# A change to a kernel

A Trainium2 kernel in raw Bass. Each change is traced through the code before it is run; then its result is given, and at the end why.

## The inputs

The reference program's inputs, by name, type and shape:

~~~text
x: float32 [8, 128, 256]
ctx_2048: float32 [8, 128, 256]
L0_attn_W_in: float32 [768, 256]
L0_attn_b_in: float32 [768]
L0_attn_W_out: float32 [256, 256]
L0_attn_b_out: float32 [256]
L0_xattn_W_fc: float32 [256, 256]
L0_xattn_b_fc: float32 [256]
L0_xattn_W_q: float32 [256, 256]
L0_xattn_b_q: float32 [256]
L0_xattn_W_k: float32 [256, 256]
L0_xattn_b_k: float32 [256]
L0_xattn_W_v: float32 [256, 256, 1, 1]
L0_xattn_b_v: float32 [256]
L0_ffn_gate_weight: float32 [64, 256]
L0_ffn_gate_up_weights: float32 [64, 256, 192]
L0_ffn_down_weights: float32 [64, 96, 256]
L1_attn_Wq: float32 [256, 256]
L1_attn_bq: float32 [256]
L1_attn_Wk: float32 [256, 256]
L1_attn_bk: float32 [256]
L1_attn_Wv: float32 [256, 256]
L1_attn_bv: float32 [256]
L1_attn_Wg: float32 [256, 256]
L1_attn_bg: float32 [256]
L1_attn_Wo: float32 [256, 256]
L1_attn_bo: float32 [256]
L1_xattn_Wq: float32 [512, 256]
L1_xattn_Wk: float32 [256, 64]
L1_xattn_Wv: float32 [256, 64]
L1_xattn_Wsk: float32 [256, 64]
L1_xattn_Wsv: float32 [256, 64]
L1_xattn_Wo: float32 [256, 256]
L1_ffn_router_weight: float32 [8, 256]
L1_ffn_gate_up_proj: float32 [8, 352, 256]
L1_ffn_down_proj: float32 [8, 256, 176]
L1_ffn_sh_gate_w: float32 [704, 256]
L1_ffn_sh_up_w: float32 [704, 256]
L1_ffn_sh_down_w: float32 [256, 704]
L1_ffn_shared_gate_w: float32 [1, 256]
~~~

## The kernel

This version passes the check below. Parts that the changes do not touch are left out, as marked.

~~~python
from contextlib import ExitStack
import numpy as np
import concourse.bass as bass
from concourse import mybir
F32 = mybir.dt.float32
F32R = mybir.dt.float32r
BF16 = mybir.dt.bfloat16
ALU = mybir.AluOpType
ACT = mybir.ActivationFunctionType
AX = mybir.AxisListType
P = 128
B = 8
T = B * P
D = 256
C = D // P
VW = 32
DH0, H0 = 16, 16
DH1, KV1, G1 = 8, 8, 4
HALF = 512
# ... lines 20 to 30 left out
def build(nc, a, out):
    ctx = ExitStack()
    with ctx:
        def sb(name, shape, dt=F32):
            return ctx.enter_context(nc.sbuf_tensor(name, shape, dt))
        sems = {}
        def S(name):
            if name not in sems:
                sems[name] = ctx.enter_context(nc.semaphore(name))
            return sems[name]
        loads = {}
        def const(layer, name, dt=F32):
            src = a[name]
# ... lines 44 to 48 left out
        def weight(layer, name):
            src = a[f"{layer}_{name}"]
# ... lines 51 to 59 left out
        W = {}
        XT = const("A", "x_t")
        hmask = const("A", "head_mask")
        causal = const("A2", "causal_bf16", BF16)
        ident16 = const("A2", "ident_bf16", BF16)
        ident = const("A2", "ident")
        X = const("A2", "x_rows")
        CTXT = const("B", "ctx_t")
# ... lines 68 to 75 left out
        assert filled["DE"] <= arena.shape[1]
        loads["D"].append((braw, a["D_brow"]))
# ... lines 78 to 89 stand in the diff
        vE = [sb(f"vE{u}", [P, 3 * KV1 * VW]) for u in range(3)]
        mcol = [sb(f"mcol{u}", [P, 32]) for u in range(2)]
# ... lines 92 to 95 left out
        pT = [sb(f"pT{u}", [P, 1024]) for u in range(2)]
        mx = [sb(f"mx{u}", [P, 8]) for u in range(2)]
        for u in range(2):
            loads["A"].append((v[u], a["A_ones_v"]))
        v3 = [x[:, :].rearrange("p (h w) -> p h w", w=VW)[:, :, 0:DH0] for x in v]
        oT = sb("oT", [P, 2, HALF])
# ... lines 102 to 108 stand in the diff
        agg = [sb(f"agg{u}", [P, 2]) for u in range(2)]
        newton8 = sb("newton8", [P, 5, 8])
        stats8 = sb("stats8", [P, B, 6])
        agg8 = sb("agg8", [P, B, 2])
# ... lines 113 to 119 stand in the diff
        rn = pT[0][:, 0:512]
        re = pT[0][:, 512:1024]
        f = [sb(f"f{u}", [P, 2 * D]) for u in range(2)]
        eg = [supT[u][:, :, :].rearrange("p c q -> p (c q)") for u in range(2)]
# ... lines 124 to 150 left out
        NW = 4
# ... lines 152 to 159 left out
        zero16 = sb("zero16", [P, HALF], BF16)
        ysb = e
        zsb = pT
# ... lines 163 to 169 stand in the diff
        Y = ps[:, 0:4, :]
        GU = [[ps[:, 4 + 2 * t + s, :] for s in range(2)] for t in range(2)]
        def tok(b):
            return bass.ds(b * P, P)
        def bc(ap, axis, n):
            x = ap.unsqueeze(axis)
# ... lines 176 to 188 stand in the diff
            return (L == "F") * per_block * BLOCKS["C"] + n
        EARLY = 5
        BEFORE = {"B": "A", "C": "B", "D": "C", "E": "D", "F": "E"}
        NEXT_IS_MOE = ("B", "E")
        def loaded(eng, layer):
            eng.wait_ge(S(f"{layer}_loaded"), 16 * len(loads[layer]))
        def settle(eng):
            eng.sem_inc(S("settled"), 1)
        def before_done(eng, L):
# ... lines 198 to 226 stand in the diff
            return n if 0 <= n < B else None
# ... lines 228 to 234 left out
        def moe_loads(sp, L):
# ... lines 236 to 238 left out
            def token_weights(x, k):
                runs = P // RUN[L]
                src = combine[L][bass.ds(x * runs, runs)]
                sp.dma_start(wbc[k][:, :], bc(src, 1, RUN[L])).then_inc(S(f"m_t{k}"), 16)
# ... lines 243 to 264 left out
            if L == "C":
                for M in ("D", "E"):
                    for t, src in loads[M]:
                        sp.dma_start(t[tuple(slice(None) for _ in t.shape)], src).then_inc(S(f"{M}_loaded"), 16)
            def refill(j, k):
                done = (j - 1) * (2 * NW) + 2 * k + 2
                sp.wait_ge(S("m_wl"), nm(L, 2, done))
                settle(sp)
                weights(j * NW + k, k)
                sp.wait_ge(S("m_a2"), nm(L, 2, done))
# ... lines 275 to 279 left out
            for k in range(BLOCKS[L] % NW):
# ... lines 281 to 296 stand in the diff
            load_weights("A")
            load_weights("A2")
            load_weights("B")
            moe_loads(sp, "C")
            def spread_queries(b):
                for t in range(2):
                    if b > 0:
                        sp.wait_ge(S("E_qma") if t else S("E_qm"), 4 * b if t else 2 * b)
                    for n, part, have in ((0, qh, "E_qh"), (2, qh, "E_qh"), (1, ql, "E_ql")):
                        sp.wait_ge(S(have), b + 1)
# ... lines 307 to 340 left out
            for h in range(2):
                sp.wait_ge(S("xn"), nb("F", 4 * h + 4))
# ... lines 343 to 345 left out
        def pe_T(pe, dst, w, src):
            for c in range(C):
                for k in range(C):
                    mm = pe.matmul(dst[:, c * P:(c + 1) * P], w[:, k, c * P:(c + 1) * P], src[:, k, :],
                                   start=(k == 0), stop=(k == C - 1))
            return mm
        def pe_rows(pe, dst, w, src):
# ... lines 353 to 482 stand in the diff
                if b > 0:
                    pe.wait_ge(S("D_rb"), 2 * b)
                    pe.wait_ge(S("D_ra"), b)
                    pe.wait_ge(S("D_v"), b)
                for n, w in enumerate(("wqk", "wgv")):
                    pe.matmul(ps[:, n, :], ones33[:, :], brow[:, n * HALF:(n + 1) * HALF], start=True, stop=False)
                    for k in range(C):
                        mm = pe.matmul(ps[:, n, :], XT[:, k, tok(b)], W["D", w][:, k, :], start=False, stop=(k == C - 1))
                    mm.then_inc(S("D_qkps" if n == 0 else "D_gvps"), 1)
            def sums(b):
# ... lines 493 to 502 left out
                for n, rows in enumerate((P // 2, P)):
                    for c in range(C):
                        for r in range(2):
                            k0, v0 = D + c * P + r * 64, c * D + r * P
                            mm = pe.matmul(ps[64 * r:64 * r + 64, 3, (n * C + c) * P:(n * C + c + 1) * P],
                                           f[u][0:rows, k0:k0 + 64], v[u][0:rows, v0:v0 + P], start=True, stop=True,
                                           tile_position=(0, 64 * r), skip_group_check=True)
# ... lines 510 to 543 left out
            def out_T(b):
                pe.wait_ge(S("E_an"), 2 * b + 2)
                for k in range(C):
                    mm = pe.transpose(MB[:, k * P:(k + 1) * P], an[:, k * P:(k + 1) * P], ident[:, :])
                mm.then_inc(S("E_atr"), 1)
            def out_project(b):
                pe.wait_ge(S("E_at"), b + 1)
                pe_rows(pe, MB[:, D:2 * D], W["E", "wo"], aT).then_inc(S("y"), 1)
            def x_T(b):
                pe.wait_ge(S("xn"), nb("E", b + 1))
                for k in range(C):
                    mm = pe.transpose(MB[:, k * P:(k + 1) * P], X[:, b, k * P:(k + 1) * P], ident[:, :])
                mm.then_inc(S("xtr"), 1)
# ... lines 557 to 677 left out
            def out_rows(b, r):
                pe.wait_ge(S("E_ot"), 2 * b + r + 1)
                if r == 0:
                    pe.wait_ge(S("xt"), nb("E", b + 1))
                else:
                    pe.wait_ge(S("E_an"), 2 * b + 1)
                for j in range(G1):
                    mm = pe.transpose(MB[:, j * P:(j + 1) * P], oT[:, r, (j % 2 * 2 + j // 2) * P:(j % 2 * 2 + j // 2 + 1) * P], ident[:, :])
                mm.then_inc(S("E_otr"), 1)
# ... lines 687 to 747 left out
        def pe_logits(pe, L, batches):
            w = 16 if L == "E" else E0
            for b in batches:
                pe.wait_ge(S("xt"), nb(L, b + 2))
                for c in range(C):
                    mm = pe.matmul(ps[:, 0, b * w:(b + 1) * w], XT[:, c, b * P:(b + 1) * P], W[L, "wr"][:, c, :],
                                   start=(c == 0), stop=(c == C - 1))
                mm.then_inc(S(f"{L}_lgps"), 1)
# ... lines 756 to 763 left out
        def pe_moe(pe, L):
# ... lines 765 to 806 left out
            for b in range(B):
                if b % 4 == 0:
                    pe.wait_ge(S("m_yt"), (L == "F") * 2 * C + b // 2 + 2)
# ... lines 810 to 813 left out
            if L == "C":
                for b in range(B):
                    pe.wait_ge(S("xn"), nb(L, b + 1))
                    for c in range(C):
                        mm = pe.transpose(ps[:, 2 * c + b // 4, (b % 4) * P:(b % 4 + 1) * P],
                                          X[:, b, c * P:(c + 1) * P], ident[:, :])
# ... lines 820 to 827 stand in the diff
            pe_moe(pe, "F")
        def act_x(act, L, b, bank):
# ... lines 830 to 889 stand in the diff
                act.wait_ge(S("D_gvps"), b + 1)
# ... lines 891 to 893 left out
                act.activation(eg[b % 2][:, :], ps[:, 1, 0:D], ACT.Exp, scale=-1.0).then_inc(S("D_eg"), 1)
                act.activation(v3[b % 2], ps[:, 1, D:2 * D].rearrange("p (h w) -> p h w", w=DH0), ACT.Copy)\
                   .then_inc(S("D_v"), 1)
            def exponentials(b):
# ... lines 898 to 900 left out
                act.activation(rn[:, :], rr[:, :], ACT.Relu, scale=-1.0).then_inc(S("D_rn"), 1)
                act.wait_ge(S("D_rn"), b + 1)
                act.activation(re[:, :], rn[:, :], ACT.Exp, scale=-1.0).then_inc(S("D_re"), 1)
# ... lines 904 to 924 left out
            def out_T(b):
                act.wait_ge(S("E_atr"), b + 1)
                act.activation(aT[:, :, :].rearrange("p c q -> p (c q)"), MB[:, 0:D], ACT.Copy)\
                   .then_inc(S("E_at"), 1)
# ... lines 929 to 959 left out
            def exps(b, k):
                n = b * STEPS + k
                act.wait_ge(S("E_sts"), n + 1)
                if n >= 8:
                    act.wait_ge(S("E_pv"), (n - 8) // 6 + 1)
                act.activation(PRING[n % 8], TRING[n % 3], ACT.Exp, scale=scale).then_inc(S("E_exp"), 1)
            def outputs(b, r):
                act.wait_ge(S("E_pv"), 2 * b + r + 1)
                if b > 0:
                    act.wait_ge(S("E_otr"), 2 * b - 1 + r)
                act.activation(oT[:, r, :].rearrange("p (x h q) -> p h x q", x=4, h=2),
                               OBK.rearrange("p (h x q) -> p h x q", x=4, h=2), ACT.Copy).then_inc(S("E_ot"), 1)
# ... lines 972 to 1043 left out
        def act_moe(act, L):
# ... lines 1045 to 1065 left out
            if L == "C":
                for h in range(2):
                    act.wait_ge(S("xtr"), nb(L, 4 * h + 4))
                    for c in range(C):
                        act.activation(XT[:, c, h * HALF:(h + 1) * HALF], ps[:, 2 * c + h, :], ACT.Copy)\
# ... lines 1071 to 1077 stand in the diff
            act_router(act, "E")
            act_moe(act, "F")
        def dve_stats(dve, L, b, u):
            dve.wait_ge(S("z"), nb(L, b + 2))
            dve.bn_stats(stats[:, :], z[u][:, :]).then_inc(S("stats"), 1)
# ... lines 1083 to 1157 stand in the diff
                rb3 = rb[:, :].rearrange("p (n two) -> p n two", two=2)
                dve.wait_ge(S("D_qkps"), b + 1)
                dve.tensor_tensor(ra[:, :], ps[:, 0, :], W["D", "cos"][:, :], ALU.mult).then_inc(S("D_ra"), 1)
                dve.tensor_tensor(rb3[:, :, 0], qk3[:, :, 1], W["D", "sin_lo"][:, :], ALU.mult).then_inc(S("D_rb"), 1)
                dve.tensor_tensor(rb3[:, :, 1], qk3[:, :, 0], W["D", "sin_hi"][:, :], ALU.mult).then_inc(S("D_rb"), 1)
# ... lines 1163 to 1166 left out
                dve.tensor_tensor(rr[:, :], ra[:, :], rb[:, :], ALU.add).then_inc(S("D_rr"), 1)
# ... lines 1168 to 1195 left out
            def residual(b):
                dve.wait_ge(S("y"), nb("E", b + 1))
                dve.tensor_tensor(z[b % 2][:, :], MB[:, D:2 * D], X[:, b, :], ALU.add).then_inc(S("z"), 1)
                dve_stats(dve, "E", b, b % 2)
            def normalized(L, b):
                u = b % 2
                dve.wait_ge(S("rstd"), nb(L, b + 1))
                dve.tensor_scalar(X[:, b, :], z[u][:, :], agg[u][:, 0:1], rstd[u][:, :], ALU.subtract, ALU.mult)\
                    .then_inc(S("xn"), 1)
# ... lines 1205 to 1359 left out
        def dve_moe(dve, L):
# ... lines 1361 to 1382 left out
            for h in range(2):
# ... lines 1384 to 1391 left out
                for b in range(4 * h, 4 * h + 4):
                    dve.wait_ge(S("stats"), nb(L, b + 1))
                    dve.bn_aggr(agg8[:, b, :], stats8[:, b, :]).then_inc(S("agg"), 1)
            for b in range(B):
                dve.wait_ge(S("agg"), nb(L, b + 1))
                dve.wait_ge(S("rstd"), nb(L, b // 4 * 4 + 4))
                dve.tensor_scalar(X[:, b, :], zsb[b // 4][:, (b % 4) * D:(b % 4 + 1) * D], agg8[:, b, 0:1],
                                  rstd8[:, b:b + 1], ALU.subtract, ALU.mult).then_inc(S("xn"), 1)
# ... lines 1400 to 1406 stand in the diff
            dve_router(dve, "E")
            dve_moe(dve, "F")
        def newton(pool, L, b, n, var, tmp, y):
            st = S("newton")
            v_, p_, t0, t1, t2 = (tmp[:, k] for k in range(5))
# ... lines 1412 to 1420 left out
            then(pool.tensor_scalar(t2, t1, -0.5, 1.5, ALU.mult, ALU.add), 5)
            pool.tensor_tensor(y, t2, p_, ALU.mult).then_inc(S("rstd"), n)
        def pool_rstd(pool, L, b, u):
# ... lines 1424 to 1468 stand in the diff
                    pool.dma_start(shared[u][96:KR, :], a["E_qrow"].bitcast(F32R)).then_inc(S("alibi_rows"), 16)
                    for t in range(2):
# ... lines 1471 to 1493 left out
        def pool_moe(pool, L):
# ... lines 1495 to 1524 left out
            for h in range(2):
# ... lines 1526 to 1539 stand in the diff
def constants():
    def bf16(x):
        return (np.ascontiguousarray(x, np.float32).view(np.uint32) >> 16).astype(np.uint16)
# ... lines 1543 to 1549 stand in the diff
        return np.where((delta >= 0) & (delta < width), np.float32(0), big)
    early, late, every = np.arange(64), 64 + np.arange(64), np.arange(P)
# ... lines 1552 to 1560 left out
    def ones_col(heads, at):
        row = np.zeros((heads, VW), np.float32)
# ... lines 1563 to 1577 left out
    for row in (-slope[:, None] * pos, slope[:, None] + 0 * pos):
        row = row.astype(np.float32).reshape(KV1, 2, 2, 2, 64).transpose(0, 3, 2, 1, 4).reshape(-1)
# ... lines 1580 to 1600 left out
        head, (e, u), tail = w.shape[:at], w.shape[at:at + 2], w.shape[at + 2:]
# ... lines 1602 to 1604 left out
        nb = BLOCKS[layer]
# ... lines 1606 to 1628 left out
    turn = np.arange(D).reshape(2, 2, 64).transpose(1, 0, 2).reshape(-1)
# ... lines 1630 to 1656 left out
~~~

## The check

Each version is built for the chip and then run in the instruction-level simulator with its race detector on. The run must end, and the outputs must be finite and agree with the reference within bounds. A version can fail by a data race, a semaphore race, a deadlock, NaN or inf, wrong values, a read of memory that it has not written, or a refusal by the build. The simulator fills memory that was never written with NaN and refuses most reads of bytes that still belong to an earlier tile. The race detector takes semaphore waits and drains, with what follows from them, as order. Queue order serves between TensorE's matmuls and transposes, except in the row-tile case below; on another engine it does not order a compute instruction's write after an earlier compute instruction's read, whatever the distance. It also counts as data races, when nothing orders them, two engines on one PSUM bank and 32-partition quadrant, reads included; two matmuls from different row tiles of one tiling mode into one bank and quadrant; and two Pool instructions in which different Q7 cores both read or both write the same 16 partitions, the cores being counted from each operand's start partition. A wait on an engine's compute instruction covers its earlier compute instructions. Most reads of SBUF or PSUM bytes last written under another tensor's name are refused, padding included.

## Change 1, to the kernel above

~~~diff
--- before.py
+++ after.py
@@ -78,12 +78,12 @@
         gmask = const("E", "group_mask")
         smask = [const("E", f"smask{h}_bf16", BF16) for h in range(2)]
         tmask = [const("E", f"tmask{h}_bf16", BF16) for h in range(2)]
-        xs = [sb(f"xs{u}", [P, C, P]) for u in range(2)]
-        cs = [sb(f"cs{u}", [P, C, P]) for u in range(2)]
-        refT = [sb(f"refT{u}", [P, C, P]) for u in range(2)]
+        refT = [sb(f"refT{u}", [P, C, P]) for u in range(3)]
         supT = [sb(f"supT{u}", [P, C, P]) for u in range(2)]
         qT = [sb(f"qT{u}", [P, C, P]) for u in range(2)]
         kbd = [sb(f"kbd{u}", [P, C, 8, P]) for u in range(2)]
+        k2 = [m[:, 0, 0:2 * C, :].rearrange("p (c s) k -> p c s k", c=C) for m in kbd]
+        bk2 = [sb(f"bk2{L}", [P, C, 2]) for L in "AB"]
         shared = [sb(f"shared{u}", [P, KV1 * G1 * P], F32R) for u in range(3)]
         qm = [m[:, :].rearrange("p (g h q) -> p g h q", g=KV1, h=2) for m in shared]
         kT = [[sb(f"kT{u}{t}", [P, 2 * P], F32R) for t in range(2)] for u in range(3)]
@@ -102,7 +102,7 @@
         rden = sb("rden", [P, 2, 16])
         an = sb("an", [P, D])
         aT = sb("aT", [P, C, P])
-        xb = sb("xb", [P, D])
+        xb = [sb(f"xb{u}", [P, D]) for u in range(2)]
         z1 = sb("zsum", [P, D])
         z = [sb(f"z{u}", [P, D]) for u in range(2)]
         stats = sb("stats", [P, 6])
@@ -113,7 +113,6 @@
         rstd8 = sb("rstd8", [P, B])
         rstd = [sb(f"rstd{u}", [P, 1]) for u in range(2)]
         minus_half = sb("minus_half", [P, 4])
-        xn = [sb(f"xn{u}", [P, D]) for u in range(2)]
         ra = e[0][:, 512:1024]
         rb = e[1][:, 0:512]
         rr = e[1][:, 512:1024]
@@ -163,7 +162,7 @@
         combine = {L: nc.dram_tensor(f"combine_{L}", [BLOCKS[L] * P // RUN[L], T], F32).ap() for L in "CF"}
         shared_row = nc.dram_tensor("shared_row", [1, T], F32).ap()
         ps = ctx.enter_context(nc.psum_tensor("ps", [P, 8, HALF], F32))
-        SLOT = [ps[:, 2 * s:2 * s + 2, :] for s in range(2)]
+        SC = ps[:, 0:4, :].rearrange("p r (c s k) -> p r c s k", c=C, s=2)
         PT = [ps[:, 4 + s, :] for s in range(2)]
         OB = ps[:, 6, :]
         MB = ps[:, 7, :]
@@ -176,13 +175,9 @@
             shape = list(x.shape)
             shape[axis] = n
             return x.to_broadcast(shape)
-        ATTN = ("A", "B", "D", "E")
-        UNITS = {"A": 2, "B": 2}
         ORDER = "ABCDEF"
         def nb(L, n):
             return ORDER.index(L) * B + n
-        def nu(L, n):
-            return sum(UNITS[M] * B for M in ORDER[:ORDER.index(L)] if M in UNITS) + n
         def nh(L, n):
             return (L == "F") * 2 * BLOCKS["C"] + n
         def nm(L, per_block, n):
@@ -198,29 +193,11 @@
             if L in BEFORE:
                 p = BEFORE[L]
                 eng.wait_ge(S("xt"), nb(L, 1))
-                if L == "F":
-                    eng.wait_ge(S("xn"), nb("F", 0))
-                else:
-                    eng.wait_ge(S("xrow"), nb(L, 2))
+                eng.wait_ge(S("xn"), nb(L, 0))
                 if p in NEXT_IS_MOE:
                     eng.wait_ge(S(f"{p}_cT"), 2 if p == "B" else 1)
-        def two_layers(eng, part, turn_L, turn_M, L, M):
-            def turn(fn, x, i, s, *have):
-                fn(s, *((x, i - k) if h else None for k, h in enumerate(have)))
-            def loop(fn, x):
-                with eng.Fori(0, B // 2 - 1) as j:
-                    turn(fn, x, j * 2 + 2, 0, True, True, True)
-                    turn(fn, x, j * 2 + 3, 1, True, True, True)
-            x = part(eng, L)
-            turn(turn_L, x, 0, 0, True, False, False)
-            turn(turn_L, x, 1, 1, True, True, False)
-            loop(turn_L, x)
-            y = part(eng, M)
-            turn_L(0, (y, 0), (x, B - 1), (x, B - 2))
-            turn_M(1, (y, 1), (y, 0), (x, B - 1))
-            loop(turn_M, y)
-            turn(turn_M, y, B, 0, False, True, True)
-            turn(turn_M, y, B + 1, 1, False, False, True)
+        def item(t):
+            return ("A", t) if 0 <= t < B else ("B", t - B) if B <= t < 2 * B else (None, None)
         def first(i):
             return isinstance(i, int) and i == 0
         def at(n):
@@ -281,16 +258,8 @@
                 refill(BLOCKS[L] // NW, k)
         @block.sync
         def _(sp):
-            sp.sem_inc(S("sub"), 2)
             sp.sem_inc(S("z"), 1)
-            sp.sem_inc(S("trb"), 2)
-            sp.sem_inc(S("pca"), 1)
-            sp.sem_inc(S("pcb"), 1)
-            sp.sem_inc(S("pv"), 2)
             sp.sem_inc(S("xt"), 1)
-            sp.sem_inc(S("xrow"), 2)
-            for L in "AB":
-                sp.sem_inc(S(f"{L}_vps"), 2)
             def load_weights(L):
                 for t, src in loads[L]:
                     sp.dma_start(t[tuple(slice(None) for _ in t.shape)], src).then_inc(S(f"{L}_loaded"), 16)
@@ -353,130 +322,127 @@
             for k in range(C):
                 mm = pe.matmul(dst, src[:, k, :], w[:, k, :], start=(k == 0), stop=(k == C - 1))
             return mm
-        def pe_attention(pe, L):
-            U = UNITS[L]
-            loaded(pe, L)
-            def slot(s, n):
-                return SLOT[(1 - s + n) % 2]
-            def project(i, s):
-                pe.wait_ge(S(f"{L}_xs"), i + 1)
-                if L == "B" or not first(i):
-                    pe.wait_ge(S("sub"), nu(L, i * 2 + 1))
-                sl = SLOT[(s + 1) % 2]
+        def pe_self_cross(pe):
+            def context(i):
+                L, b = item(i)
+                if i == B:
+                    loaded(pe, "B")
+                pe.wait_ge(S("xt"), nb("A", b + 2))
+                pe.wait_ge(S("pc"), 4 * i - 4)
+                pe_T(pe, PT[1][:, 0:D], W["B", "wfc"], XT[:, :, tok(b)])
+                pe_T(pe, PT[1][:, D:2 * D], W["B", "wfc"], CTXT[:, :, tok(b)]).then_inc(S("fcps"), 1)
+            def project(i):
+                L, b = item(i)
                 if L == "A":
-                    pe_T(pe, sl[:, 0, 0:D], W[L, "wq"], xs[s])
-                    pe_T(pe, sl[:, 0, D:2 * D], W[L, "wk"], xs[s]).then_inc(S("A_qkps"), 1)
-                if L == "B":
-                    pe_T(pe, sl[:, 0, 0:D], W[L, "wfc"], xs[s])
-                    pe_T(pe, sl[:, 0, D:2 * D], W[L, "wfc"], cs[s]).then_inc(S("B_fcps"), 1)
-            def project2(i, s):
+                    if i > 1:
+                        pe.wait_ge(S("pc"), 4 * i - 4)
+                    if i == 1:
+                        pe.wait_ge(S("v"), 1)
+                    q_, k_, v_ = XT[:, :, tok(b)], XT[:, :, tok(b)], XT[:, :, tok(b)]
+                else:
+                    pe.wait_ge(S("fc"), 4 * b + 4)
+                    q_, k_, v_ = refT[i % 3], supT[i % 2], supT[i % 2]
+                pe_T(pe, PT[0][:, 0:D], W[L, "wq"], q_)
+                pe_T(pe, PT[0][:, D:2 * D], W[L, "wk"], k_).then_inc(S("qkps"), 1)
+                pe_rows(pe, PT[1][:, 0:D], W[L, "wv"], v_).then_inc(S("vps"), 1)
+            def scores(i):
+                L, b = item(i)
+                if i == 0:
+                    loaded(pe, "A2")
+                pe.wait_ge(S("q"), 2 * i + 2)
+                pe.wait_ge(S("kb"), 4 * i + 4)
+                if i > 0:
+                    pe.wait_ge(S("sub"), 2 * i)
                 if L == "A":
-                    pe_rows(pe, SLOT[(s + 1) % 2][:, 1, 0:D], W[L, "wv"], xs[s]).then_inc(S("A_vps"), 1)
-                if L == "B":
-                    sl = SLOT[(s + 1) % 2]
-                    pe.wait_ge(S("B_fc"), i * 4 + 4)
-                    pe_T(pe, sl[:, 1, 0:D], W[L, "wq"], refT[s])
-                    pe_T(pe, sl[:, 1, D:2 * D], W[L, "wk"], supT[s]).then_inc(S("B_qkps"), 1)
-                    pe_rows(pe, sl[:, 0, 0:D], W[L, "wv"], supT[s]).then_inc(S("B_vps"), 1)
-            def scores(b, s, n):
-                g = b * U + n
-                u = 1 - s
-                sl = slot(s, n)
-                if n == 0 and L == "A" and first(b):
-                    loaded(pe, "A2")
-                pe.wait_ge(S(f"{L}_q"), b * 2 + n + 1)
-                pe.wait_ge(S(f"{L}_kbd"), b * 2 + n + 1)
-                if n == 0:
-                    pe.wait_ge(S("sub"), nu(L, g + 2))
+                    for r in range(4):
+                        pe.matmul(ps[:, r, :], ident16[:, :], causal[:, :], start=True, stop=False, skip_group_check=True)
+                for c in range(C):
+                    for r in range(4):
+                        lo = slice(32 * r, 32 * r + 32)
+                        mm = pe.matmul(ps[:, r, c * D:(c + 1) * D], qT[i % 2][lo, c, :], k2[i % 2][lo, c],
+                                       start=(L == "B"), stop=True, tile_position=(32 * r, 0), skip_group_check=True)
+                mm.then_inc(S("sps"), 1)
+            def transposes(i, u):
+                pe.wait_ge(S("exp"), 2 * i + u + 1)
+                if u == 0:
+                    pe.wait_ge(S("q"), 2 * min(i + 2, 2 * B))
+                    pe.wait_ge(S("kb"), 4 * min(i + 2, 2 * B))
+                    pe.wait_ge(S("v"), min(i + 2, 2 * B))
                 else:
-                    pe.wait_ge(S(f"{L}_v"), b + 1)
+                    pe.wait_ge(S("pc"), 4 * i + 2)
                 for h in range(2):
-                    if L == "A":
-                        pe.matmul(sl[:, h, :], ident16[:, :], causal[:, :], start=True, stop=False)
-                    mm = pe.matmul(sl[:, h, :], qT[u][:, n, :], kbd[u][:, n, 4 * h:4 * h + 4, :],
-                                   start=(L == "B"), stop=True)
-                mm.then_inc(S("sps"), 1)
-            def transposes(b, n):
-                g = b * U + n
-                pe.wait_ge(S("exp"), nu(L, g + 1))
-                for h, (free, done) in enumerate((("pca", "tra"), ("pcb", "trb"))):
-                    pe.wait_ge(S(free), nu(L, g + 1))
                     for q in range(4):
-                        at = (h * 4 + q) * P
-                        mm = pe.transpose(PT[h][:, q * P:(q + 1) * P], e[n % 2][:, at:at + P], ident[:, :])
-                    mm.then_inc(S(done), 1)
-            def values(b, s, n):
-                g = b * U + n
-                u = 1 - s
-                pe.wait_ge(S("pca"), nu(L, g + 2))
-                pe.wait_ge(S("pcb"), nu(L, g + 2))
-                if n == 0:
-                    if not (L == "A" and isinstance(b, int) and b == 0):
-                        pe.wait_ge(S("ot"), {"A": 0, "B": B}[L] + b)
-                for h in range(8):
-                    r, blk, head = 32 * (h % 4), 2 * n + h // 4, 8 * n + h
-                    mm = pe.matmul(OB[r:r + VW, blk * P:(blk + 1) * P], v[u][:, head * VW:(head + 1) * VW],
-                                   pT[n % 2][:, h * P:(h + 1) * P], start=True, stop=True,
-                                   tile_position=(0, r))
+                        at_ = (h * 4 + q) * P
+                        mm = pe.transpose(PT[h][:, q * P:(q + 1) * P], e[u][:, at_:at_ + P], ident[:, :])
+                    mm.then_inc(S("tr"), 1)
+            def values(i, u):
+                pe.wait_ge(S("pc"), 4 * i + 2 * u + 2)
+                if u == 0:
+                    pe.wait_ge(S("v"), i + 1)
+                    if i > 0:
+                        pe.wait_ge(S("ot"), i)
+                for c in range(C):
+                    for m in range(4):
+                        head, j = 8 * c + 4 * u + m, (m // 2) * 4 + 2 * c + m % 2
+                        mm = pe.matmul(OB[32 * m:32 * m + 32, (2 * c + u) * P:(2 * c + u + 1) * P],
+                                       v[i % 2][:, head * VW:(head + 1) * VW], pT[u][:, j * P:(j + 1) * P],
+                                       start=True, stop=True, tile_position=(0, 32 * m))
                 mm.then_inc(S("pv"), 1)
-            def out_rows(c, r):
-                pe.wait_ge(S("ot"), {"A": 0, "B": B}[L] + c + r + 1)
-                pe.wait_ge(S("xt"), nb(L, c + 1))
+            def out_rows(i):
+                pe.wait_ge(S("ot"), i + 1)
+                pe.wait_ge(S("z"), i + 1)
+                if i >= 2:
+                    pe.wait_ge(S("xt"), i)
                 for k in range(4):
-                    mm = pe.transpose(MB[:, k * P:(k + 1) * P], oT[:, r, k * P:(k + 1) * P], ident[:, :])
-                mm.then_inc(S(f"{L}_otr"), 1)
-            def out_T(c):
-                pe.wait_ge(S(f"{L}_an"), c + 1)
+                    mm = pe.transpose(MB[:, k * P:(k + 1) * P], oT[:, 0, k * P:(k + 1) * P], ident[:, :])
+                mm.then_inc(S("otr"), 1)
+            def out_T(i):
+                pe.wait_ge(S("an"), i + 1)
                 for k in range(C):
                     mm = pe.transpose(MB[:, k * P:(k + 1) * P], an[:, k * P:(k + 1) * P], ident[:, :])
-                mm.then_inc(S(f"{L}_atr"), 1)
-            def out_project(c):
-                pe.wait_ge(S(f"{L}_at"), c + 1)
-                pe_rows(pe, MB[:, D:2 * D], W[L, "wo"], aT).then_inc(S("y"), 1)
-            def ref_rows(c, s):
-                pe.wait_ge(S("B_an"), c + 1)
+                mm.then_inc(S("A_atr"), 1)
+            def out_project(i):
+                pe.wait_ge(S("A_at"), i + 1)
+                pe_rows(pe, MB[:, D:2 * D], W["A", "wo"], aT).then_inc(S("y"), 1)
+            def ref_rows(i):
+                pe.wait_ge(S("an"), i + 1)
                 for k in range(C):
-                    mm = pe.transpose(MB[:, D + k * P:D + (k + 1) * P], refT[s][:, k, :], ident[:, :])
+                    mm = pe.transpose(MB[:, D + k * P:D + (k + 1) * P], refT[i % 3][:, k, :], ident[:, :])
                 mm.then_inc(S("y"), 1)
-            def x_T(c, s):
-                pe.wait_ge(S("xn"), nb(L, c + 1))
+            def x_T(i):
+                L, b = item(i)
+                pe.wait_ge(S("xn"), i + 1)
+                pe.wait_ge(S("z"), min(i + 3, 2 * B + 1))
+                pe.wait_ge(S("xt"), i + 1)
                 for k in range(C):
-                    mm = pe.transpose(MB[:, k * P:(k + 1) * P], xn[s][:, k * P:(k + 1) * P], ident[:, :])
+                    mm = pe.transpose(MB[:, k * P:(k + 1) * P], X[:, b, k * P:(k + 1) * P], ident[:, :])
                 mm.then_inc(S("xtr"), 1)
-            return dict(L=L, project=project, project2=project2, scores=scores, transposes=transposes,
-                        values=values, out_rows=out_rows, out_T=out_T, out_project=out_project,
-                        ref_rows=ref_rows, x_T=x_T)
-        def pe_two(s, p, c, f):
-            (P_, pb), (C_, cb), (F_, fb) = (x or (None, None) for x in (p, c, f))
-            if f:
-                F_["out_rows"](fb, 0)
-            if c:
-                C_["scores"](cb, s, 1)
-            if f and F_["L"] == "B":
-                F_["ref_rows"](fb, s)
-            if f and F_["L"] == "A":
-                F_["out_T"](fb)
-            if p:
-                P_["project"](pb, s)
-            if f and F_["L"] == "A":
-                F_["out_project"](fb)
-            if p and P_["L"] == "A":
-                P_["project2"](pb, s)
-            if c:
-                C_["transposes"](cb, 0)
-            if p and P_["L"] == "B":
-                P_["project2"](pb, s)
-            if c:
-                C_["transposes"](cb, 1)
-                C_["values"](cb, s, 0)
-            if p:
-                P_["scores"](pb, 1 - s, 0)
-            if c:
-                C_["values"](cb, s, 1)
-            if f:
-                if not c:
-                    pe_logits(nc.tensor, F_["L"], range(EARLY))
-                F_["x_T"](fb, s)
+            loaded(pe, "A")
+            for t in range(2 * B + 4):
+                (lp, _), (ls, _), (lo, _), (lx, _) = item(t), item(t - 1), item(t - 2), item(t - 4)
+                if lx:
+                    x_T(t - 4)
+                if lp == "B":
+                    context(t)
+                if ls:
+                    scores(t - 1)
+                if lo:
+                    out_rows(t - 2)
+                if lp:
+                    project(t)
+                if lo == "A":
+                    out_T(t - 2)
+                if lo == "B":
+                    ref_rows(t - 2)
+                if ls:
+                    transposes(t - 1, 0)
+                if lo == "A":
+                    out_project(t - 2)
+                if ls:
+                    transposes(t - 1, 1)
+                    values(t - 1, 0)
+                    values(t - 1, 1)
+            pe_logits(pe, "B", range(B))
         LATE = {B + 1: (B - 4,), B + 2: (B - 3, B - 2), B + 3: (B - 1,)}
         def pe_linear_cross(pe):
             def project(b):
@@ -820,8 +786,7 @@
                     mm.then_inc(S("xtr"), 1)
         @block.tensor
         def _(pe):
-            two_layers(pe, pe_attention, pe_two, pe_two, "A", "B")
-            pe_logits(pe, "B", range(EARLY, B))
+            pe_self_cross(pe)
             pe_moe(pe, "C")
             pe_linear_cross(pe)
             pe_logits(pe, "E", range(EARLY, B))
@@ -830,60 +795,70 @@
             act.wait_ge(S("xtr"), nb(L, b + 1))
             act.activation(XT[:, :, tok(b)], bank[:, 0:D].rearrange("p (c q) -> p c q", c=C), ACT.Copy)\
                .then_inc(S("xt"), 1)
-        def act_attention(act, L):
-            U = UNITS[L]
-            scale = 0.25
-            loaded(act, L)
-            def relu(i, s):
-                act.wait_ge(S("B_fcps"), i + 1)
-                for n, dst in enumerate((refT, supT)):
+        def act_self_cross(act):
+            def context(i):
+                L, b = item(i)
+                act.wait_ge(S("fcps"), b + 1)
+                if b >= 3:
+                    act.wait_ge(S("y"), i - 2)
+                if b >= 2:
+                    act.wait_ge(S("vps"), i - 1)
+                for n, dst in enumerate((refT[i % 3], supT[i % 2])):
                     for c in range(C):
-                        at = n * D + c * P
-                        act.activation(dst[s][:, c, :], SLOT[(s + 1) % 2][:, 0, at:at + P], ACT.Relu,
-                                       bias=W[L, "bfc"][:, c:c + 1]).then_inc(S("B_fc"), 1)
-            def queries(i, s):
-                act.wait_ge(S(f"{L}_qkps"), i + 1)
+                        act.activation(dst[:, c, :], PT[1][:, n * D + c * P:n * D + (c + 1) * P], ACT.Relu,
+                                       bias=W["B", "bfc"][:, c:c + 1]).then_inc(S("fc"), 1)
+            def queries_keys(i):
+                L, b = item(i)
+                act.wait_ge(S("qkps"), i + 1)
+                if i >= 2:
+                    act.wait_ge(S("sps"), i - 1)
                 for c in range(C):
-                    act.activation(qT[s][:, c, :], SLOT[(s + 1) % 2][:, 0 if L == "A" else 1, c * P:(c + 1) * P],
-                                   ACT.Identity, bias=W[L, "bq"][:, c:c + 1]).then_inc(S(f"{L}_q"), 1)
-            def exps(b, n):
-                act.wait_ge(S("sub"), nu(L, b * U + n + 3))
-                act.activation(e[n % 2][:, :], e[n % 2][:, :], ACT.Exp, scale=scale).then_inc(S("exp"), 1)
-            def copies(b, n):
-                g = b * U + n
-                act.wait_ge(S("pv"), nu(L, g + 1))
-                for h, (ready, done) in enumerate((("tra", "pca"), ("trb", "pcb"))):
-                    act.wait_ge(S(ready), nu(L, g + 1 + 2 * h))
-                    act.activation(pT[n % 2][:, h * HALF:(h + 1) * HALF], PT[h], ACT.Copy).then_inc(S(done), 1)
-            def outputs(b, r):
-                act.wait_ge(S("pv"), nu(L, b * U + (r + 1) * U + 2))
-                act.activation(oT[:, r, :], OB, ACT.Copy).then_inc(S("ot"), 1)
-            def out_T(c):
-                act.wait_ge(S(f"{L}_atr"), c + 1)
-                act.activation(aT[:, :, :].rearrange("p c q -> p (c q)"), MB[:, 0:D], ACT.Copy)\
-                   .then_inc(S(f"{L}_at"), 1)
-            return dict(L=L, relu=relu, queries=queries, exps=exps, copies=copies, outputs=outputs, out_T=out_T)
-        def act_two(s, p, c, f):
-            (P_, pb), (C_, cb), (F_, fb) = (x or (None, None) for x in (p, c, f))
-            if c:
-                C_["exps"](cb, 0)
-            if f and F_["L"] == "A":
-                F_["out_T"](fb)
-            if p and P_["L"] == "B":
-                P_["relu"](pb, s)
-            if c:
-                C_["exps"](cb, 1)
-            if p and P_["L"] == "A":
-                P_["queries"](pb, s)
-            if c:
-                C_["copies"](cb, 0)
-            if p and P_["L"] == "B":
-                P_["queries"](pb, s)
-            if c:
-                C_["copies"](cb, 1)
-                C_["outputs"](cb, 0)
-            if f:
-                act_x(nc.scalar, F_["L"], fb, MB)
+                    act.activation(qT[i % 2][:, c, :], PT[0][:, c * P:(c + 1) * P], ACT.Identity,
+                                   bias=W[L, "bq"][:, c:c + 1]).then_inc(S("q"), 1)
+                if i % B == 0:
+                    act.wait_ge(S("bk2"), 2 * (i // B) + 2)
+                for c in range(C):
+                    for n in range(2):
+                        act.activation(k2[i % 2][:, c, n, :], PT[0][:, D + c * P:D + (c + 1) * P], ACT.Identity,
+                                       bias=bk2[i // B][:, c, n:n + 1], scale=hmask[:, n:n + 1]).then_inc(S("kb"), 1)
+            def exps(i, u):
+                act.wait_ge(S("sub"), 2 * i + u + 1)
+                act.activation(e[u][:, :], e[u][:, :], ACT.Exp, scale=0.25).then_inc(S("exp"), 1)
+            def copies(i, u):
+                if i > 0:
+                    act.wait_ge(S("pv"), 2 * i - 1 + u)
+                for h in range(2):
+                    act.wait_ge(S("tr"), 4 * i + 2 * u + h + 1)
+                    act.activation(pT[u][:, h * HALF:(h + 1) * HALF], PT[h], ACT.Copy).then_inc(S("pc"), 1)
+            def outputs(i):
+                act.wait_ge(S("pv"), 2 * i + 2)
+                if i > 0:
+                    act.wait_ge(S("otr"), i)
+                act.activation(oT[:, 0, :], OB, ACT.Copy).then_inc(S("ot"), 1)
+            def out_T(i):
+                act.wait_ge(S("A_atr"), i + 1)
+                act.activation(aT[:, :, :].rearrange("p c q -> p (c q)"), MB[:, 0:D], ACT.Copy).then_inc(S("A_at"), 1)
+            loaded(act, "A")
+            for t in range(2 * B + 4):
+                (lp, _), (ls, _), (lo, _), (lx, bx) = item(t), item(t - 1), item(t - 2), item(t - 4)
+                if lo:
+                    outputs(t - 2)
+                if lx:
+                    act_x(act, lx, bx, MB)
+                if lp == "B":
+                    if t == B:
+                        loaded(act, "B")
+                    context(t)
+                if ls:
+                    exps(t - 1, 0)
+                if lp:
+                    queries_keys(t)
+                if lo == "A":
+                    out_T(t - 2)
+                if ls:
+                    exps(t - 1, 1)
+                    copies(t - 1, 0)
+                    copies(t - 1, 1)
         def act_linear_cross(act):
             scale = float(1.0 / np.sqrt(np.float32(DH1)))
             def gates(b):
@@ -1071,7 +1046,7 @@
                            .then_inc(S("xt"), 2)
         @block.scalar
         def _(act):
-            two_layers(act, act_attention, act_two, act_two, "A", "B")
+            act_self_cross(act)
             act_router(act, "B")
             act_moe(act, "C")
             act_linear_cross(act)
@@ -1083,75 +1058,80 @@
             dve.wait_ge(S("stats"), nb(L, b + 1))
             settle(dve)
             dve.bn_aggr(agg[u][:, :], stats[:, :]).then_inc(S("agg"), 1)
-        def dve_x(dve, L, b, u):
-            dve.wait_ge(S("rstd"), nb(L, b + 1))
-            dve.wait_ge(S("xrow"), nb(L, b + 1))
-            dve.tensor_scalar(xn[u][:, :], z[u][:, :], agg[u][:, 0:1], rstd[u][:, :], ALU.subtract, ALU.mult)\
-               .then_inc(S("xn"), 1)
-        def dve_attention(dve, L):
-            U = UNITS[L]
-            loaded(dve, L)
-            def keys(i, s):
-                dve.wait_ge(S(f"{L}_q"), i * 2 + 2)
+        def dve_self_cross(dve):
+            def masked_biases(n):
+                L = "AB"[n]
+                loaded(dve, L)
                 for c in range(C):
-                    at = D + c * P
-                    dve.scalar_tensor_tensor(kbd[s][:, c], bc(SLOT[(s + 1) % 2][:, 0 if L == "A" else 1, at:at + P], 1, 8),
-                                             W[L, "bk"][:, c:c + 1], bc(hmask[:, :], 2, P), ALU.add, ALU.mult)\
-                       .then_inc(S(f"{L}_kbd"), 1)
-            def values(i, s):
-                src = SLOT[(s + 1) % 2][:, 1 if L == "A" else 0, 0:D].rearrange("p (h w) -> p h w", w=DH0)
-                dve.wait_ge(S(f"{L}_vps"), i + 3)
+                    dve.tensor_scalar(bk2[n][:, c, :], hmask[:, 0:2], W[L, "bk"][:, c:c + 1], None, ALU.mult)\
+                       .then_inc(S("bk2"), 1)
+            def unit(i, u):
+                if u == 0:
+                    dve.wait_ge(S("sps"), i + 1)
+                s3 = SC[:, 2 * u:2 * u + 2].rearrange("p r c s k -> p (r c s) k")
+                dve.reduce_max(mx[u][:, :], s3, AX.X).then_inc(S("mx"), 1)
+                dve.wait_ge(S("mx"), 2 * i + u + 1)
+                if i > 0:
+                    dve.wait_ge(S("tr"), 4 * i - 2 + 2 * u)
+                dve.tensor_tensor(e[u][:, :].rearrange("p (h k) -> p h k", h=8), s3, bc(mx[u][:, :], 2, P),
+                                  ALU.subtract).then_inc(S("sub"), 1)
+            def values(i):
+                L, b = item(i)
+                src = PT[1][:, 0:D].rearrange("p (h w) -> p h w", w=DH0)
+                dve.wait_ge(S("vps"), i + 1)
+                if i >= 2:
+                    dve.wait_ge(S("pv"), 2 * i - 2)
                 if L == "A":
-                    dve.tensor_tensor(v3[s], src, W[L, "bv"].rearrange("p (h w) -> p h w", w=DH0), ALU.add)\
-                       .then_inc(S("A_v"), 1)
+                    dve.tensor_tensor(v3[i % 2], src, W[L, "bv"].rearrange("p (h w) -> p h w", w=DH0), ALU.add)\
+                       .then_inc(S("v"), 1)
                 else:
-                    dve.tensor_copy(v3[s], src).then_inc(S("B_v"), 1)
-            def unit(b, s, n):
-                g = b * U + n
-                hn = 8
-                sl = SLOT[(1 - s + n) % 2]
-                s3 = sl.rearrange("p a (h k) -> p (a h) k", k=1024 // hn)
-                dve.wait_ge(S("sps"), nu(L, g + 1))
-                dve.reduce_max(mx[n % 2][:, 0:hn], s3, AX.X).then_inc(S("mx"), 1)
-                dve.wait_ge(S("mx"), nu(L, g + 1))
-                dve.wait_ge(S("trb"), nu(L, g + 1))
-                dve.tensor_tensor(e[n % 2][:, :].rearrange("p (h k) -> p h k", h=hn), s3,
-                                  bc(mx[n % 2][:, 0:hn], 2, 1024 // hn), ALU.subtract).then_inc(S("sub"), 1)
-            def normalize(c, r):
-                dve.wait_ge(S(f"{L}_otr"), c + 1)
+                    dve.tensor_copy(v3[i % 2], src).then_inc(S("v"), 1)
+            def normalize(i):
+                dve.wait_ge(S("otr"), i + 1)
                 o = MB.rearrange("p (h w) -> p h w", w=VW)
                 dve.reciprocal(rden[:, 0, :], o[:, :, DH0]).then_inc(S("rden"), 1)
-                dve.wait_ge(S("rden"), {"A": 0, "B": B}[L] + c + 1)
+                dve.wait_ge(S("rden"), i + 1)
+                if 0 < i < B:
+                    dve.wait_ge(S("A_atr"), i)
+                if i == B:
+                    dve.wait_ge(S("A_atr"), B)
                 dve.tensor_tensor(an[:, :].rearrange("p (h w) -> p h w", w=DH0), o[:, :, 0:DH0],
-                                  bc(rden[:, 0, :], 2, DH0), ALU.mult).then_inc(S(f"{L}_an"), 1)
-            def residual(c, s):
-                dve.wait_ge(S("y"), nb(L, c + 1))
-                dve.wait_ge(S("xb"), c + 1 + B * ATTN.index(L))
+                                  bc(rden[:, 0, :], 2, DH0), ALU.mult).then_inc(S("an"), 1)
+            def residual(i):
+                L, b = item(i)
+                dve.wait_ge(S("y"), i + 1)
+                dve.wait_ge(S("xb"), i + 1)
                 if L == "B":
-                    dve.wait_ge(S("B_an"), c + 1)
+                    dve.wait_ge(S("an"), i + 1)
                     dve.tensor_tensor(z1[:, :], MB[:, D:2 * D], an[:, :], ALU.add).then_inc(S("B_z1"), 1)
-                    dve.wait_ge(S("B_z1"), c + 1)
-                    dve.tensor_tensor(z[s][:, :], z1[:, :], xb[:, :], ALU.add).then_inc(S("z"), 1)
+                    dve.wait_ge(S("B_z1"), b + 1)
+                    dve.tensor_tensor(z[i % 2][:, :], z1[:, :], xb[i % 2][:, :], ALU.add).then_inc(S("z"), 1)
                 else:
-                    dve.tensor_tensor(z[s][:, :], MB[:, D:2 * D], xb[:, :], ALU.add).then_inc(S("z"), 1)
-                dve_stats(dve, L, c, s)
-            return dict(L=L, keys=keys, values=values, unit=unit, normalize=normalize, residual=residual)
-        def dve_two(s, p, c, f):
-            (P_, pb), (C_, cb), (F_, fb) = (x or (None, None) for x in (p, c, f))
-            if c:
-                C_["unit"](cb, s, 0)
-            if f:
-                F_["normalize"](fb, 0)
-            if c:
-                C_["unit"](cb, s, 1)
-            if f:
-                F_["residual"](fb, s)
-            if p:
-                P_["keys"](pb, s)
-            if f:
-                dve_x(nc.vector, F_["L"], fb, s)
-            if p:
-                P_["values"](pb, s)
+                    dve.tensor_tensor(z[i % 2][:, :], MB[:, D:2 * D], xb[i % 2][:, :], ALU.add).then_inc(S("z"), 1)
+                dve_stats(dve, L, b, i % 2)
+            def normalized(i):
+                L, b = item(i)
+                dve.wait_ge(S("rstd"), i + 1)
+                dve.wait_ge(S("xb"), i + 1)
+                dve.tensor_scalar(X[:, b, :], z[i % 2][:, :], agg[i % 2][:, 0:1], rstd[i % 2][:, :],
+                                  ALU.subtract, ALU.mult).then_inc(S("xn"), 1)
+            masked_biases(0)
+            for t in range(2 * B + 3):
+                (lp, _), (ls, _), (lo, _), (lx, _) = item(t), item(t - 1), item(t - 2), item(t - 3)
+                if t == 2:
+                    masked_biases(1)
+                if ls:
+                    unit(t - 1, 0)
+                if lo:
+                    normalize(t - 2)
+                if ls:
+                    unit(t - 1, 1)
+                if lp:
+                    values(t)
+                if lx:
+                    normalized(t - 3)
+                if lo:
+                    residual(t - 2)
         def dve_linear_cross(dve):
             def rotary(b):
                 qk3 = ps[:, 0, :].rearrange("p (n two) -> p n two", two=2)
@@ -1400,7 +1380,7 @@
         @block.vector
         def _(dve):
             dve.memset(zero16[:, :], 0.0).then_inc(S("zero16"), 1)
-            two_layers(dve, dve_attention, dve_two, dve_two, "A", "B")
+            dve_self_cross(dve)
             dve_router(dve, "B")
             dve_moe(dve, "C")
             dve_linear_cross(dve)
@@ -1424,45 +1404,27 @@
             pool.wait_ge(S("agg"), nb(L, b + 1))
             settle(pool)
             newton(pool, L, b, 1, agg[u][:, 1:2], newton8[:, :, 0:1], rstd[u][:, :])
-        def pool_keep(pool, L, b, u):
-            pool.wait_ge(S("xn"), nb(L, b + 1))
-            settle(pool)
-            pool.tensor_copy(X[:, bass.ds(b, 1), :].rearrange("p b d -> p (b d)"), xn[u][:, :])\
-                .then_inc(S("xrow"), 1)
-        def pool_attention(pool, L):
-            loaded(pool, L)
-            if L == "B":
-                pool.wait_ge(S(f"{BEFORE[L]}_vps"), B + 2)
-            def stage(i, s):
-                pool.wait_ge(S(f"{L}_vps"), i + 1)
+        def pool_self_cross(pool):
+            def residual(i):
+                L, b = item(i)
+                if L == "A" and b == 0:
+                    loaded(pool, "A2")
+                if L == "B" and b == 0:
+                    loaded(pool, "B")
+                if i >= 2:
+                    pool.wait_ge(S("z"), i)
+                if L == "B":
+                    pool.wait_ge(S("xn"), b + 1)
                 settle(pool)
-                if L == "A" and isinstance(i, int) and i == 1:
-                    loaded(pool, "A2")
-                if L == "B":
-                    pool.wait_ge(S("xt"), nb(BEFORE[L], i + 2))
-                    settle(pool)
-                if L == "B":
-                    pool.tensor_copy(cs[s][:, :, :], CTXT[:, :, tok(i)])
-                pool.tensor_copy(xs[s][:, :, :], XT[:, :, tok(i)]).then_inc(S(f"{L}_xs"), 1)
-            def residual(c):
-                pool.wait_ge(S("z"), nb(L, c + 1))
-                settle(pool)
-                if L == "B":
-                    pool.wait_ge(S("xrow"), nb(BEFORE[L], c + 3))
-                    settle(pool)
-                row = X[:, bass.ds(c, 1), :].rearrange("p b d -> p (b d)")
-                bias = {"A": "bo", "B": "bv"}[L]
-                pool.tensor_tensor(xb[:, :], row, W[L, bias][:, :], ALU.add).then_inc(S("xb"), 1)
-            return dict(L=L, stage=stage, residual=residual)
-        def pool_turn(s, p, c, f):
-            (P_, pb), (F_, fb) = (x or (None, None) for x in (p, f))
-            if p:
-                P_["stage"](pb, s)
-            if f:
-                F_["residual"](fb)
-            if f:
-                pool_rstd(nc.gpsimd, F_["L"], fb, s)
-                pool_keep(nc.gpsimd, F_["L"], fb, s)
+                pool.tensor_tensor(xb[i % 2][:, :], X[:, b, :], W[L, "bo" if L == "A" else "bv"][:, :], ALU.add)\
+                    .then_inc(S("xb"), 1)
+            loaded(pool, "A")
+            residual(0)
+            for t in range(2, 2 * B + 2):
+                if t - 1 < 2 * B:
+                    residual(t - 1)
+                L, b = item(t - 2)
+                pool_rstd(pool, L, b, t % 2)
         def pool_linear_cross(pool):
             def alibi_rows():
                 for u in range(3):
@@ -1526,14 +1488,11 @@
                 four = slice(4 * h, 4 * h + 4)
                 pool.wait_ge(S("agg"), nb(L, 4 * h + 4))
                 newton(pool, L, 4 * h, 4, agg8[:, four, 1], newton8[:, :, four], rstd8[:, four])
-            if L == "C":
-                pool.wait_ge(S("xn"), nb(L, B))
-                pool.sem_inc(S("xrow"), B)
         @block.gpsimd
         def _(pool):
             pool.memset(minus_half[:, :], -0.5).then_inc(S("half"), 1)
             pool.wait_ge(S("half"), 1)
-            two_layers(pool, pool_attention, pool_turn, pool_turn, "A", "B")
+            pool_self_cross(pool)
             pool_moe(pool, "C")
             pool_linear_cross(pool)
             pool_moe(pool, "F")
@@ -1543,7 +1502,7 @@
     big = np.float32(-1e30)
     q, k = np.arange(P)[:, None], np.arange(P)[None, :]
     c = {}
-    c["head_mask"] = (np.arange(P)[:, None] // DH0 == np.arange(8)[None, :]).astype(np.float32)
+    c["head_mask"] = (np.arange(P)[:, None] % 32 // DH0 == np.arange(2)[None, :]).astype(np.float32)
     c["causal_bf16"] = bf16(np.tile(np.where(k > q, big, np.float32(0)), (1, 4)))
     def window(q, tokens, width):
         delta = q[:, None] - tokens[None, :]
~~~

### Trace

1. The diff, hunk by hunk.
- Buffers: `xs`, `cs` and `xn` go; `refT` grows to 3, `xb` to 2; `k2` is a view of `kbd`; `bk2` is new.
- PSUM: `SC` spans banks 0-3; `PT` is 4 and 5, `OB` 6, `MB` 7.
- Helpers: `nu`, `two_layers` and `UNITS` go; `item(t)` maps 0-7 to A and 8-15 to B; `before_done` waits on `xn`.
- SP: only the initial `z` and `xt` increments stay.
- PE, ACT, DVE and Pool get unrolled `*_self_cross` pipelines over 16 items.
- `pool_moe` loses its `xrow` increment; `head_mask` becomes two columns.

2. Space. Removed: 6 tiles of 1 KiB per partition. Added: two of 1 KiB and two of 16 bytes. The total shrinks.

3. Are heads still matched? Partition p of chunk c belongs to head 8c + p//16. Row group r holds heads 8c+2r and 8c+2r+1, and the mask `% 32 // DH0` separates them as s = 0, 1. Bank r, columns c·256 + s·128, therefore holds head 8c+2r+s. `unit` u takes banks 2u and 2u+1 in order (r c s), so block j = r'·4+2c+s. `values` uses head 8c+4u+m and j = (m//2)·4+2c+m%2, which agrees with m = 2r'+s. The output goes to rows 32m, block 2c+u = head//4, the old layout. `k2` computes mask·k + mask·bk, because ACTIVATE is func(scale·in+bias).

4. Row tiles. `tile_position=(32 * r, 0)` writes only bank r, so two row tiles never share a bank. In A a full-height `ident16` matmul with `start=True` writes bank r first, then row tile r accumulates into it. Is that pair a conflict? The rule concerns different row tiles of one tiling mode; the full-array matmul is another mode. The Trainium skill's TensorE page says matmuls start and end in program order. Whether the detector treats this pair as ordered is the remaining doubt. In B, c=1 with `start=True` clears bits of the bank, but c=0 is already complete there and nothing accumulates: by the Trainium skill's PSUM page, `first_mm` clears bits, not data. Operand shapes are 32×128 by 32×256, starting at 0/32/64/96.

5. Banks 0-3 over items. `scores(i)` waits `sub` ≥ 2i, both subtractions of item i-1. `unit(i,0)` waits `sps` ≥ i+1. That same wait orders the rewrite of `mx[u]` after the earlier subtraction. `e[u]` is rewritten after `tr` ≥ 4i-2+2u: for i=1, u=0 that is 2, for u=1 it is 4, exactly the transposes of item 0. Closed.

6. Bank 4. `project(i)` needs `copies(i-2)`: `pc` ≥ 4(i-1) = 4i-4, as written; in B `context` on the same queue waits it. For i=1, `scores(0)` earlier in the queue waited `q` ≥ 2 and `kb` ≥ 4. The transposes of item i wait `q` ≥ 2(i+2) and `kb` ≥ 4(i+2), the reads of project(i+1), which precedes them. The last item is capped by `min(i + 2, 2 * B)`.

7. Bank 5. Does `context(8)` overwrite what DVE `values(7)` reads? `transposes(6,0)` had already waited `v` ≥ 8. `project(8)` waits `fc` ≥ 4, so the Relu reads are done. Transposes for u=1 wait `pc` ≥ 4i+2. `project(1)` waits `v` ≥ 1. No open pair of engines.

8. Bank 7, turn t=6. `x_T(2)` waits `z` ≥ 5; `z` starts at 1, so 5 means residual(3), the last reader from turn 5. `xt` ≥ 3 means act_x(1). `out_rows(4)` waits `xt` ≥ 4, act_x(2). `out_T(4)` waits `an` ≥ 5, covering the reciprocal too; `out_project(4)` waits `A_at` ≥ 5, so ACT has read the low half. In B `ref_rows` waits `an`. In the tail `x_T(15)` waits `z` ≥ 17 = 1+16. Closed.

9. Bank 6. `values(i,0)` waits `ot` ≥ i; `outputs(i)` waits `pv` ≥ 2i+2. `oT` reuse waits `otr` ≥ i; `pT[u]` reuse waits `pv` ≥ 2i-1+u, which is values(i-1,u).

10. Single-engine overwrites on DVE. Queue order does not protect them.
- `stats`: residual(i+1) follows normalized(i), which waits `rstd` ≥ i+1, and Pool reached that only after `agg` ≥ i+1.
- `z[i%2]`, `agg[i%2]`: residual(i) waits `y` ≥ i+1, whose matmul follows `x_T(i-2)`, which waited `xn` ≥ i-1.
- `rden`: `otr` ≥ i+1 follows out_T or ref_rows of i-1, which waited `an`.
- `an` in B: read by residual(i-1); `out_rows(i)` waits `z` ≥ i+1, so `otr` covers it. In A, `A_atr` ≥ i.
- `v[i%2]`: `pv` ≥ 2i-2.

11. ACT buffers. `qT` and `k2` wait `sps` ≥ i-1, scores(i-2). `refT[i % 3]` waits `y` ≥ i-2, ref_rows(i-3). `supT` waits `vps` ≥ i-1, project(i-2). `aT`: the `A_atr` wait covers the earlier out_project(i-1) on PE. `bk2` is waited at 2 and 4.

12. Pool. `xb[i%2]` waits `z` ≥ i, residual(i-2). In B, `xn` ≥ b+1 gives the updated row; i=8 waits `xn` ≥ 1. normalized(i) waits `xb` ≥ i+1 before overwriting X. `newton8` is reused after `agg` ≥ i+2, and DVE reached that only past `rstd` ≥ i+1. All operands start at partition 0, so Q7 cores do not cross.

13. Deadlock, turn t=9. PE: x_T(5), context(9), scores(8), out_rows(7), project(9), out_T(7), transposes(8,0), out_project(7), transposes(8,1), values. ACT: outputs(7), act_x(5), context(9), exps(8,0), queries_keys(9), out_T(7), exps(8,1), copies. Each ACT wait is met by a PE step already issued. DVE: unit(8,0), normalize(7), unit(8,1), values(9), normalized(6), residual(7). transposes(8,0) needs `v` ≥ 10; values(9) needs project(9) and old `pv` only. x_T(5) needs normalized(5) and residual(6), both of DVE turn 8. normalized(6) needs Pool's rstd(6), whose inputs are of turn 8. Turns 18 and 19 only drain. No cycle.

14. First reads and counts. XT, `v` ones and `hmask` arrive with A; `ident` with A2, waited by scores(0); CTXT with B, waited at i=8. SP starts these loads without waiting on compute. The totals of `xn`, `y`, `mx`, `ot`, `rden` stay 16, 16, 32, 16, 16. `before_done("C")` waits `xn` ≥ 16, the sixteenth normalization. The first `z` and `xt` waits can only be met by SP, since the other increments come after them. Left-out lines that might name `xrow` or `kbd` cannot be judged.

15. New operands. `tensor_scalar` takes `bk` as a [P,1] fp32 scalar; ACT's bias and scale are [P,1] SBUF columns; `reduce_max` reads a mergeable (r c s) view, and the subtraction has only one PSUM tensor input.

16. Forecast. No printed wait is short, and no cycle appears. The riskiest new access is the row-tiled accumulation in `scores`, closed by one bank per r and `pe.wait_ge(S("sub"), 2 * i)`. The residual doubt is how the check sees the full-height matmul beside it, and unseen lines. A pass is expected.

Verdict before the run: it passes the check (chance of passing: 77 in 100).

### Result

The version passed the check. It also gave the right result on a Trainium2 chip.

## Why change 1 passed

A near version failed with a data race:

~~~text
PsumBankConflict: PSUM bank conflict (core 0): PE WRITE(ps) and the earlier Activation READ(ps) both use PSUM bank 7, partitions 0-31, and nothing orders them: the earlier instruction is Activation instruction #263 and engine PE is only synchronized with Activation instructions through #262.
Prior Instruction I-5102 : ACT Activation wait:S[xtr]>=15 out=[dt.float32@c_x_t_set+768:[[2048, 128], [1024, 2], [1, 128]]] in=[dt.float32@ps_set+3584:[[4096, 128], [1, 256]], 0, 1, 0] func=ActivationFunctionType.Copy  update:S[xt]++1
[cut]
~~~

From that version to this one:

~~~diff
--- before.py
+++ after.py
@@ -414,4 +414,5 @@
                 pe.wait_ge(S("xn"), i + 1)
                 pe.wait_ge(S("z"), min(i + 3, 2 * B + 1))
+                pe.wait_ge(S("xt"), i + 1)
                 for k in range(C):
                     mm = pe.transpose(MB[:, k * P:(k + 1) * P], X[:, b, k * P:(k + 1) * P], ident[:, :])
~~~

Bank 7 (`MB`) holds the transposes of `x_T`, and `act_x` reads them out on ACT. The bank could most easily break while the pipeline drains. From `x_T(1)` to `x_T(14)`, an earlier PE wait already orders the previous read: `out_rows(i+1)`, one turn before `x_T(i)`, waits `xt` ≥ i+1. Since `xt` starts at 1, that means `act_x(i-1)` is done. There is no `out_rows(16)`, so nothing gives this to `x_T(15)` in the last turn. Its `z` wait of 17 covers only `residual(15)`, work of an earlier turn than `act_x(14)`.

The line `pe.wait_ge(S("xt"), i + 1)` in `x_T` supplies it: `xt` ≥ 16, so `act_x(14)` has finished. The near version lacks only that line. Its message names the ACT read I-5102 with `wait:S[xtr]>=15`, which is `act_x(14)`. It says PE is synchronized with ACT through #262 while the read is #263. The PE write is not identified in the message; it is likely `x_T(15)`.

The deciding rule comes from the check and the message: two engines on one PSUM bank and 32-partition quadrant need an order. The Trainium skill's PSUM page says the same collision is a hardware error. The near version was not run on a chip as far as is shown.

The trace in hindsight. The forecast was right. Step 8 decided bank 7: it tied `x_T` to `xt` (value 3 for item 2, meaning `act_x(1)`). It has a gap at the tail, where it closes on `z` ≥ 17 alone and omits `xt` ≥ 16, the only wait that orders `act_x(14)` before `x_T(15)`.

Step 13 is false in "Each ACT wait is met by a PE step already issued": `exps` waits on `sub`, which DVE increments in `unit`.

The pass settles for the checker step 4's doubt about the full-height matmul beside the row tiles, and step 14's doubt about left-out lines naming `xrow` or `kbd`; the right result on the chip shows no harm there in that run.

To carry over. When a software pipeline is unrolled, check each PSUM bank in the drain turns: a wait carried by a stage that has already ended, here `out_rows`, no longer orders the last writer after another engine's read.
